# Experts convolution stage: new row split between TensorE and VectorE, more PSUM banks in flight, and an earlier gate for the next group

A Trainium2 kernel in raw Bass, reviewed for correctness before it was run.

## The reference

~~~python
import numpy as np
import jax
import jax.numpy as jnp
def _softmax(x, axis=-1):
    return jax.nn.softmax(x, axis=axis)
def _gelu(x):
    return jax.nn.gelu(x, approximate=True)
def _silu(x):
    return jax.nn.silu(x)
def _sigmoid(x):
    return jax.nn.sigmoid(x)
def _layernorm(x, axis=-1, eps=1e-05):
    m = jnp.mean(x, axis=axis, keepdims=True)
    v = jnp.var(x, axis=axis, keepdims=True)
    return (x - m) / jnp.sqrt(v + eps)
def _scatter_add(tgt, idx, src, axis=0):
    return tgt.at[idx].add(src)
def _segment_sum(src, seg, n):
    return jax.ops.segment_sum(src, seg, n)
kernel_name = 'mk_conv_preact_d2_conv_nchw64_r2_ae7098'
def setup_inputs(seed: int=0):
    np.random.seed(seed)
    _w = jnp.asarray
    def _rec_inputs():
        import jax
        import jax.numpy as jnp
        _gk = jax.random.key(seed)
        x = -0.0001329 + 0.9999 * jax.random.normal(jax.random.fold_in(_gk, 1), (32, 32, 96, 96), jnp.float32)
        return x
    x = _rec_inputs()
    def _L0_conv_setup():
        import jax, jax.numpy as jnp
        import numpy as np
        from jax import lax
        E, K = (6, 3)
        def _dwconv(x, w, b):
            y = lax.conv_general_dilated(x, w, window_strides=(1, 1), padding=[(1, 1), (1, 1)], dimension_numbers=('NCHW', 'OIHW', 'NCHW'), feature_group_count=w.shape[0])
            return y + b[None, :, None, None]
        def _gate(x, fc0_w, fc0_b, fc1_w, fc1_b):
            pooled = jnp.max(x, axis=(2, 3)) + jnp.mean(x, axis=(2, 3))
            g = jax.nn.leaky_relu(pooled @ fc1_w.T + fc1_b, 0.2)
            noise = jax.nn.softplus(pooled @ fc0_w.T + fc0_b)
            nz = (noise - noise.mean(axis=1, keepdims=True)) / jnp.std(noise, axis=1, ddof=1, keepdims=True)
            _, idx = lax.top_k(g + nz, K)
            b_rows = jnp.arange(g.shape[0])[:, None]
            mask = jnp.zeros_like(g).at[b_rows, idx].set(1.0)
            logits = jnp.where(mask > 0, g, -jnp.inf)
            return jax.nn.softmax(logits, axis=1)
        key = jax.random.key(seed)
        ks = jax.random.split(key, 9)
        B, C, H, W = (32, 32, 96, 96)
        return {'x': jax.random.normal(ks[0], (B, C, H, W), jnp.float32), 'fc0_w': jax.random.normal(ks[1], (E, C), jnp.float32) * 0.1, 'fc0_b': jax.random.normal(ks[2], (E,), jnp.float32) * 0.1, 'fc1_w': jax.random.normal(ks[3], (E, C), jnp.float32) * 0.1, 'fc1_b': jax.random.normal(ks[4], (E,), jnp.float32) * 0.1, 'w1': jax.random.normal(ks[5], (E, C, 1, 3, 3), jnp.float32) * 0.1, 'b1': jax.random.normal(ks[6], (E, C), jnp.float32) * 0.1, 'w2': jax.random.normal(ks[7], (E, C, 1, 3, 3), jnp.float32) * 0.1, 'b2': jax.random.normal(ks[8], (E, C), jnp.float32) * 0.1}
    _L0_conv_all = _L0_conv_setup()
    _L0_conv_in = {k: v for k, v in _L0_conv_all.items() if k in ('fc0_w', 'fc0_b', 'fc1_w', 'fc1_b', 'w1', 'b1', 'w2', 'b2')}
    del _L0_conv_all
    def _L1_conv_setup():
        import jax, jax.numpy as jnp
        import numpy as np
        P = 8
        def _forward(x, w_in, dw_k, fft_filter, w_out):
            b, c, H, W = x.shape
            x = jnp.einsum('oc,bchw->bohw', w_in, x)
            C2 = x.shape[1]
            xp = x.reshape(b, C2, H // P, P, W // P, P).transpose(0, 1, 2, 4, 3, 5)
            xf = jnp.fft.rfft2(xp.astype(jnp.float32)) * fft_filter
            xp = jnp.fft.irfft2(xf, s=(P, P))
            x = xp.transpose(0, 1, 2, 4, 3, 5).reshape(b, C2, H, W)
            y = jax.lax.conv_general_dilated(x, dw_k, window_strides=(1, 1), padding='SAME', dimension_numbers=('NCHW', 'OIHW', 'NCHW'), feature_group_count=C2)
            hid = C2 // 2
            x1, x2 = (y[:, :hid], y[:, hid:])
            g = jax.nn.gelu(x1, approximate=False) * x2
            return jnp.einsum('oc,bchw->bohw', w_out, g)
        key = jax.random.key(seed)
        k1, k2, k3, k4 = jax.random.split(key, 4)
        dim, hidden = (32, 85)
        h2 = hidden * 2
        x = jax.random.normal(k1, (4, dim, 128, 128), dtype=jnp.float32)
        w_in = jax.random.normal(k2, (h2, dim), dtype=jnp.float32) * 0.02
        dw_k = jax.random.normal(k3, (h2, 1, 3, 3), dtype=jnp.float32) * 0.02
        fft_filter = jnp.ones((h2, 1, 1, P, P // 2 + 1), dtype=jnp.float32)
        w_out = jax.random.normal(k4, (dim, hidden), dtype=jnp.float32) * 0.02
        return {'x': x, 'w_in': w_in, 'dw_k': dw_k, 'fft_filter': fft_filter, 'w_out': w_out}
    _L1_conv_all = _L1_conv_setup()
    _L1_conv_in = {k: v for k, v in _L1_conv_all.items() if k in ('w_in', 'dw_k', 'fft_filter', 'w_out')}
    del _L1_conv_all
    return {'x': x, 'L0_conv_fc0_w': _L0_conv_in['fc0_w'], 'L0_conv_fc0_b': _L0_conv_in['fc0_b'], 'L0_conv_fc1_w': _L0_conv_in['fc1_w'], 'L0_conv_fc1_b': _L0_conv_in['fc1_b'], 'L0_conv_w1': _L0_conv_in['w1'], 'L0_conv_b1': _L0_conv_in['b1'], 'L0_conv_w2': _L0_conv_in['w2'], 'L0_conv_b2': _L0_conv_in['b2'], 'L1_conv_w_in': _L1_conv_in['w_in'], 'L1_conv_dw_k': _L1_conv_in['dw_k'], 'L1_conv_fft_filter': _L1_conv_in['fft_filter'], 'L1_conv_w_out': _L1_conv_in['w_out']}
def reference(x, L0_conv_fc0_w, L0_conv_fc0_b, L0_conv_fc1_w, L0_conv_fc1_b, L0_conv_w1, L0_conv_b1, L0_conv_w2, L0_conv_b2, L1_conv_w_in, L1_conv_dw_k, L1_conv_fft_filter, L1_conv_w_out):
    import jax
    import jax.numpy as jnp
    def _L0_conv_ref(x, fc0_w, fc0_b, fc1_w, fc1_b, w1, b1, w2, b2):
        import jax, jax.numpy as jnp
        import numpy as np
        from jax import lax
        E, K = (6, 3)
        def _dwconv(x, w, b):
            y = lax.conv_general_dilated(x, w, window_strides=(1, 1), padding=[(1, 1), (1, 1)], dimension_numbers=('NCHW', 'OIHW', 'NCHW'), feature_group_count=w.shape[0])
            return y + b[None, :, None, None]
        def _gate(x, fc0_w, fc0_b, fc1_w, fc1_b):
            pooled = jnp.max(x, axis=(2, 3)) + jnp.mean(x, axis=(2, 3))
            g = jax.nn.leaky_relu(pooled @ fc1_w.T + fc1_b, 0.2)
            noise = jax.nn.softplus(pooled @ fc0_w.T + fc0_b)
            nz = (noise - noise.mean(axis=1, keepdims=True)) / jnp.std(noise, axis=1, ddof=1, keepdims=True)
            _, idx = lax.top_k(g + nz, K)
            b_rows = jnp.arange(g.shape[0])[:, None]
            mask = jnp.zeros_like(g).at[b_rows, idx].set(1.0)
            logits = jnp.where(mask > 0, g, -jnp.inf)
            return jax.nn.softmax(logits, axis=1)
        cof = _gate(x, fc0_w, fc0_b, fc1_w, fc1_b)
        out = jnp.zeros_like(x)
        for e in range(E):
            h = _dwconv(x, w1[e], b1[e])
            h = jax.nn.relu(h)
            h = _dwconv(h, w2[e], b2[e])
            out = out + cof[:, e][:, None, None, None] * h
        return out
    def _L1_conv_ref(x, w_in, dw_k, fft_filter, w_out):
        import jax, jax.numpy as jnp
        import numpy as np
        P = 8
        def _forward(x, w_in, dw_k, fft_filter, w_out):
            b, c, H, W = x.shape
            x = jnp.einsum('oc,bchw->bohw', w_in, x)
            C2 = x.shape[1]
            xp = x.reshape(b, C2, H // P, P, W // P, P).transpose(0, 1, 2, 4, 3, 5)
            xf = jnp.fft.rfft2(xp.astype(jnp.float32)) * fft_filter
            xp = jnp.fft.irfft2(xf, s=(P, P))
            x = xp.transpose(0, 1, 2, 4, 3, 5).reshape(b, C2, H, W)
            y = jax.lax.conv_general_dilated(x, dw_k, window_strides=(1, 1), padding='SAME', dimension_numbers=('NCHW', 'OIHW', 'NCHW'), feature_group_count=C2)
            hid = C2 // 2
            x1, x2 = (y[:, :hid], y[:, hid:])
            g = jax.nn.gelu(x1, approximate=False) * x2
            return jnp.einsum('oc,bchw->bohw', w_out, g)
        return _forward(x, w_in, dw_k, fft_filter, w_out)
    def _gn(v, G=32, eps=1e-05):
        B_, C_, H_, W_ = v.shape
        g = v.reshape(B_, G, C_ // G, H_, W_)
        m = jnp.mean(g, axis=(2, 3, 4), keepdims=True)
        s = jnp.var(g, axis=(2, 3, 4), keepdims=True)
        return ((g - m) / jnp.sqrt(s + eps)).reshape(v.shape)
    def _ln_c(v, eps=1e-06):
        m = jnp.mean(v, axis=1, keepdims=True)
        s = jnp.var(v, axis=1, keepdims=True)
        return (v - m) / jnp.sqrt(s + eps)
    def _ln_t(v, eps=1e-05):
        m = jnp.mean(v, axis=-1, keepdims=True)
        s = jnp.var(v, axis=-1, keepdims=True)
        return (v - m) / jnp.sqrt(s + eps)
    def _to_tokens(v):
        B_, C_, H_, W_ = v.shape
        return v.reshape(B_, C_, H_ * W_).transpose(0, 2, 1)
    def _from_tokens(t, like):
        B_, C_, H_, W_ = like.shape
        return t.transpose(0, 2, 1).reshape(B_, C_, H_, W_)
    x = x + _L0_conv_ref(_gn(x), L0_conv_fc0_w, L0_conv_fc0_b, L0_conv_fc1_w, L0_conv_fc1_b, L0_conv_w1, L0_conv_b1, L0_conv_w2, L0_conv_b2)
    x = x + _L1_conv_ref(_gn(x), L1_conv_w_in, L1_conv_dw_k, L1_conv_fft_filter, L1_conv_w_out)
    return x
_drawn_inputs = setup_inputs
def setup_inputs(seed=0):
    import zlib
    import numpy as np
    out = dict(_drawn_inputs(seed))
    spreads = {'L1_conv_fft_filter': (1.0, 0.6)}
    factors = {'L0_conv_fc0_w': 4.745,
     'L0_conv_fc1_b': 8.0,
     'L0_conv_b1': 4.307,
     'L1_conv_w_in': 8.0,
     'L1_conv_dw_k': 8.0,
     'L1_conv_w_out': 8.0}
    for name, (base, spread) in spreads.items():
        noise = np.random.default_rng([zlib.crc32(name.encode()), seed]).standard_normal(out[name].shape)
        drawn = base * np.exp(spread * noise) if base else spread * noise
        out[name] = jnp.asarray(drawn.astype(out[name].dtype))
    for name, factor in factors.items():
        out[name] = (out[name] * factor).astype(out[name].dtype)
    return out
~~~

## The kernel before

This version passed the check below.

Parts that the change does not touch are left out, as marked.

~~~python
from contextlib import ExitStack
import numpy as np
import concourse.bass as bass
from concourse import mybir
F32 = mybir.dt.float32
ALU = mybir.AluOpType
ACT = mybir.ActivationFunctionType
AX = mybir.AxisListType
P = 128
B, C, H, W = 32, 32, 96, 96
E, K = 6, 3
IMG = P // C
G = B // IMG
PX = H * W
WP = W + 2
HP = H + 2
TAPS = [(dy, dx) for dy in range(3) for dx in range(3)]
NT = len(TAPS)
GN_EPS = 1e-5
HID = 85
H2 = 2 * HID
T8 = 8
SR = T8
NS = H // SR
NPAIR = W // (2 * T8)
SPX = SR * W
NF = T8 // 2 + 1
def hartley_pairs():
    m = np.arange(T8)
    a = 2 * np.pi * ((m[:, None, None, None] * m[None, None, :, None]
                      + m[None, :, None, None] * m[None, None, None, :]) % T8) / T8
    cas = np.cos(a) + np.sin(a)
    full = np.zeros((T8, 2, T8, 2, T8, T8))
    for j in range(2):
        full[:, j, :, j] = cas
    return full.reshape(P, P).astype(np.float32)
def filter_spread():
    s = np.zeros((T8, NF, 2, T8, T8))
    for u in range(T8):
        for v in range(T8):
            mu = (-u) % T8
            if v in (0, T8 // 2):
                s[u, v, :, u, v] += 0.5
                s[mu, v, :, u, v] += 0.5
            elif v < T8 // 2:
                s[u, v, :, u, v] = 1.0
            else:
                s[mu, T8 - v, :, u, v] = 1.0
    return s.reshape(T8 * NF, P).astype(np.float32)
CH = 5
R1, R2 = 45, 35
N1, N2 = R1 // CH, R2 // CH
BN_ROWS = 4
NBN = H // BN_ROWS
GATE = ["veps", "negm", "rstd", "center", "pool1", "pool2", "pooled", "pmask", "logits", "z", "g", "nabs",
        "exp", "ln", "noise", "nsum", "nmean", "dev", "sq", "ss", "var", "istd", "score", "gt", "eq", "tie",
        "cmp", "rank", "hot", "gp", "gsel", "gmax", "nmax", "cexp", "csum", "crec", "cof", "bcast", "bc",
        "pr0", "pr1", "pr2", "wsel", "w1", "b1", "w2", "cb", "cbs", "bx"]
NG = len(GATE)
def experts_part(nc, x, fc0_w, fc0_b, fc1_w, fc1_b, w1, b1, w2, b2, x1, norm2):
    mask = nc.inline_tensor(np.kron(np.eye(IMG), np.ones((C, 1))).astype(np.float32), name="image_mask")
    mask_t = nc.inline_tensor(np.kron(np.eye(IMG), np.ones((1, C))).astype(np.float32), name="image_mask_t")
    tri_c = nc.inline_tensor(np.tile(np.tril(np.ones((E, E)), -1).reshape(1, E, E), (IMG, 1, 1)).astype(np.float32), name="lower_first")
    slot_c = nc.inline_tensor(np.tile(np.arange(K).reshape(1, K), (IMG, 1)).astype(np.float32), name="slot_numbers")
    eye_c = nc.inline_tensor(np.eye(P, dtype=np.float32), name="eye1")
    xg = x.rearrange("(g b) c h w -> g (b c) h w", b=IMG)
    x1g = x1.ap().rearrange("g p (h w) -> g p h w", h=H)
    with ExitStack() as ctx:
        def sb(name, shape):
            return ctx.enter_context(nc.sbuf_tensor(name, shape, F32))
        def sem(name):
            return ctx.enter_context(nc.semaphore(name))
        X = [sb(f"x_pad{q}", [P, HP, WP]) for q in range(2)]
        Hd = [sb(f"hidden{s}", [P, HP, WP]) for s in range(K)]
        diag = [sb(f"diag{q}", [P, NT, P]) for q in range(2)]
        ident = sb("ident", [P, P])
        wall = sb("wall", [P, E, 20])
        fc = sb("fc", [P, 2 * E])
        fcb = sb("fcb", [IMG, 2 * E])
        m4 = sb("m4", [P, IMG])
        m4t = sb("m4t", [IMG, P])
        tri = sb("tri", [IMG, E, E])
        slots = sb("slots", [IMG, K])
        mhalf = sb("mhalf", [P, 1])
        bn = sb("bn", [P, NBN, 6])
        bn1 = sb("bn1", [P, NBN, 6])
        mv = sb("mv", [P, 2])
        mv1 = sb("mv1", [P, 2])
# ... lines 89 to 93 left out
        R = sb("R", [IMG, K * E + K])
        bc = sb("bc", [P, K * E + K])
        prod = sb("prod", [P, K, 20, E])
        wsel = sb("wsel", [P, K, 20])
        w1c = [sb(f"w1c{q}", [P, K, NT]) for q in range(2)]
        w2c = [sb(f"w2c{q}", [P, K, NT]) for q in range(2)]
        b1c = [sb(f"b1c{q}", [P, K]) for q in range(2)]
        cb = sb("cb", [P, K + 1])
        bxc = [sb(f"bxc{q}", [P, 1]) for q in range(2)]
        ps = [ctx.enter_context(nc.psum_tensor(f"ps{i}", [P, 512], F32)) for i in range(8)]
        VEPS, NEGM, RSTD, MX, SUMC, P1, P2, PL, PM = 0, 1, 2, 3, 4, 5, 6, 7, 8
# ... lines 105 to 110 left out
        PE_G = K * N1 + K + 0
# ... lines 112 to 117 left out
        s_bns = sem("x_stats")
        s_gate = sem("gate_steps")
        s_pl = sem("gate_logits")
        s_diag = sem("diag_built")
        s_pe = sem("pe_units")
        s_ev = sem("c1_pe_evacuated")
        s_tap0 = sem("c1_tap0")
        s_tap1 = sem("c1_taps")
        s_relu = sem("c1_relu")
        s_xb = sem("x_biased")
        s_tap2 = sem("c2_taps")
        s_add = sem("c2_pe_added")
        s_b2 = sem("x1_stats")
        block = ctx.enter_context(nc.Block())
        inner = lambda t, r0, r1: t[:, 1 + r0:1 + r1, 1:1 + W]
        shifted = lambda t, r0, r1, k: t[:, r0 + TAPS[k][0]:r1 + TAPS[k][0], TAPS[k][1]:TAPS[k][1] + W]
        gate_at = lambda g, name: g * NG + GATE.index(name) + 1
        at = lambda g, per, n: g * per + (per + n)
        NCONST = 5 + 7 * IMG + IMG
        def groups(eng, body):
            with eng.Fori(0, G // 2 - 1) as i:
                for q in range(2):
                    body(i * 2 + q, i, q, True)
            for q in range(2):
                body(G - 2 + q, G // 2 - 1, q, q == 0)
        @block.sync
        def _(sp):
# ... lines 145 to 149 left out
            for h in range(2):
                sp.dma_start(inner(X[0], 48 * h, 48 * h + 48), xg[0][:, 48 * h:48 * h + 48]).then_inc(s_x[0], 16)
            cdma(m4[:, :], mask.ap())
            cdma(m4t[:, :], mask_t.ap())
            cdma(tri[:, :, :], tri_c.ap())
            cdma(slots[:, :], slot_c.ap())
            cdma(ident[:, :], eye_c.ap())
            with nc.allow_non_contiguous_dma(reason="small weight tables, once"):
                for b in range(IMG):
# ... lines 159 to 166 left out
                    cdma(fcb[b:b + 1, E:2 * E], fc0_b.rearrange("(a e) -> a e", a=1))
            def body(g, i, q, more):
                if more:
                    sp.wait_ge(s_set, 2)
                    sp.wait_ge(s_st[1 - q], i * 16 + (16 + 16 * q))
                    for h in range(2):
                        sp.dma_start(inner(X[1 - q], 48 * h, 48 * h + 48),
                                     xg[g + 1][:, 48 * h:48 * h + 48]).then_inc(s_x[1 - q], 16)
                sp.wait_ge(s_add, at(g, N2, N2))
                sp.wait_ge(s_tap2, at(g, K * NT, K * NT))
                sp.dma_start(x1g[g], inner(X[q], 0, H)).then_inc(s_st[q], 16)
                sp.wait_ge(s_b2, at(g, B2_G, B2_G))
                sp.dma_start(norm2.ap()[g], st2[:, :]).then_inc(s_n2, 16)
            groups(sp, body)
            for q in range(2):
                sp.wait_ge(s_st[q], (G // 2 + 1) * 16)
            sp.wait_ge(s_n2, (G + 1) * 16)
        @block.gpsimd
        def _(pool):
            pool.sem_inc(s_diag, 2 * K)
            nc.gpsimd.memset(X[0][:, :, :], 0.0).then_inc(s_set, 1)
            nc.gpsimd.memset(X[1][:, :, :], 0.0).then_inc(s_set, 1)
            nc.gpsimd.memset(mhalf[:, :], -0.5).then_inc(s_set, 1)
            for s in range(K):
                nc.gpsimd.memset(Hd[s][:, :, :], 0.0).then_inc(s_set, 1)
            pool.wait_ge(s_const, 16 * NCONST)
            pool.wait_ge(s_set, 3)
            def rstd(gi):
                pool.wait_ge(s_gate, gate_at(gi, "negm"))
                nc.gpsimd.tensor_tensor(c1(RSTD), c1(VEPS), mhalf[:, :], ALU.pow).then_inc(s_gate, 1)
            def istd_(gi):
                pool.wait_ge(s_gate, gate_at(gi, "var"))
                nc.gpsimd.tensor_tensor(istd, var, mhalf[0:IMG, :], ALU.pow).then_inc(s_gate, 1)
            rstd(0)
            istd_(0)
            def body(g, i, q, more):
                for k in range(2 * K):
                    n = k - 2
                    if n < 0:
                        pool.wait_ge(s_gate, g * NG + NG)
                        pool.wait_ge(s_pe, g * PE_G + (PE_G + n + 1))
                    else:
                        pool.wait_ge(s_pe, at(g, PE_G, (n + 1) * N1 if n < K else K * N1 + n - K + 1))
                    wt = (w1c if k < K else w2c)[q][:, k % K, :]
                    nc.gpsimd.tensor_tensor(diag[k % 2][:, :, :],
                                            ident[:, :].unsqueeze(1).broadcast_to([P, NT, P]),
                                            wt.unsqueeze(2).broadcast_to([P, NT, P]), ALU.mult).then_inc(s_diag, 1)
                    if k == K and more:
                        rstd(g + 1)
                if more:
                    istd_(g + 1)
                pool.wait_ge(s_b2, at(g, B2_G, NBN + 2))
                nc.gpsimd.tensor_tensor(v1[:, 1:2], v1[:, 0:1], mhalf[:, :], ALU.pow).then_inc(s_b2, 1)
            groups(pool, body)
        @block.scalar
        def _(act):
            act.sem_inc(s_ev, K * N1)
            act.sem_inc(s_tap0, K)
            act.sem_inc(s_relu, K)
            act.sem_inc(s_xb, 1)
            def center(gi, q):
                act.wait_ge(s_gate, gate_at(gi, "rstd"))
                act.wait_ge(s_bns, gi * (NBN + 2) + (NBN + 2))
                nc.scalar.activation(inner(X[q], 0, H), inner(X[q], 0, H), ACT.Identity,
                                     bias=c1(NEGM), accum_out=c1(SUMC)).then_inc(s_gate, 1)
            def gate_noise(gi):
                act.wait_ge(s_gate, gate_at(gi, "nabs"))
                nc.scalar.activation(ex[:, 0:E], na[:, 0:E], ACT.Exp).then_inc(s_gate, 1)
                act.wait_ge(s_gate, gate_at(gi, "exp"))
                nc.scalar.activation(ln[:, 0:E], ex[:, 0:E], ACT.Ln, bias=1.0).then_inc(s_gate, 1)
            def gate_softmax(gi):
                act.wait_ge(s_gate, gate_at(gi, "nmax"))
                nc.scalar.activation(cexp, gsel, ACT.Exp, bias=nmax).then_inc(s_gate, 1)
            act.wait_ge(s_set, 3 + K)
            center(0, 0)
            gate_noise(0)
            gate_softmax(0)
            def body(g, i, q, more):
                act.wait_ge(s_gate, g * NG + NG)
                for s in range(K):
                    act.wait_ge(s_tap2, g * (K * NT) + (s + 1) * NT)
                    act.wait_ge(s_pe, g * PE_G + (K * N1 + s + 1))
                    nc.scalar.activation(inner(Hd[s], R1, H), shifted(X[q], R1, H, 0), ACT.Identity,
                                         scale=w1c[q][:, s, 0:1], bias=b1c[q][:, s:s + 1]).then_inc(s_tap0, 1)
                for s in range(K):
                    for n in range(N1):
                        u = s * N1 + n
                        act.wait_ge(s_pe, at(g, PE_G, u + 1))
                        nc.scalar.activation(inner(Hd[s], n * CH, n * CH + CH),
                                             ps[u % 2][:, 0:CH * W].rearrange("p (h w) -> p h w", h=CH),
                                             ACT.Relu, bias=b1c[q][:, s:s + 1]).then_inc(s_ev, 1)
                    act.wait_ge(s_tap1, at(g, K * (NT - 1), (s + 1) * (NT - 1)))
                    nc.scalar.activation(inner(Hd[s], R1, H), inner(Hd[s], R1, H), ACT.Relu).then_inc(s_relu, 1)
                nc.scalar.activation(inner(X[q], R2, H), inner(X[q], R2, H), ACT.Identity,
                                     bias=bxc[q][:, :]).then_inc(s_xb, 1)
                if more:
                    center(g + 1, 1 - q)
                    gate_noise(g + 1)
                    gate_softmax(g + 1)
            groups(act, body)
        @block.tensor
        def _(pe):
            pe.sem_inc(s_pe, PE_G)
            def logits(gi):
                pe.wait_ge(s_gate, gate_at(gi, "pmask"))
                nc.tensor.matmul(ps[7][0:IMG, 0:2 * E], c1(PM, IMG), fc[:, :], start=True, stop=True).then_inc(s_gate, 1)
            def spread(gi):
                pe.wait_ge(s_gate, gate_at(gi, "cof"))
                nc.tensor.matmul(ps[7][:, 32:32 + K * E + K], m4t[:, :], R[:, :], start=True, stop=True).then_inc(s_gate, 1)
            pe.wait_ge(s_const, 16 * NCONST)
            logits(0)
            spread(0)
            def body(g, i, q, more):
                for s in range(K):
                    pe.wait_ge(s_diag, at(g, 2 * K, s + 1))
                    for n in range(N1):
                        u = s * N1 + n
                        if u < 2:
                            pe.wait_ge(s_add, g * N2 + N2)
                        else:
                            pe.wait_ge(s_ev, at(g, K * N1, u - 1))
                        for k in range(NT):
                            last = nc.tensor.matmul(ps[u % 2][:, 0:CH * W], diag[s % 2][:, k, :],
                                                    shifted(X[q], n * CH, n * CH + CH, k),
                                                    start=(k == 0), stop=(k == NT - 1))
                        last.then_inc(s_pe, 1)
                for s in range(K):
                    pe.wait_ge(s_diag, at(g, 2 * K, K + s + 1))
                    pe.wait_ge(s_ev, at(g, K * N1, K * N1))
                    for n in range(N2):
                        for k in range(NT):
                            last = nc.tensor.matmul(ps[n][:, 0:CH * W], diag[(K + s) % 2][:, k, :],
                                                    shifted(Hd[s], n * CH, n * CH + CH, k),
                                                    start=(s == 0 and k == 0), stop=(s == K - 1 and k == NT - 1))
                    last.then_inc(s_pe, 1)
                    if more and s == 0:
                        logits(g + 1)
                    if more and s == 1:
                        spread(g + 1)
            groups(pe, body)
        @block.vector
        def _(dve):
            dve.sem_inc(s_tap1, K * (NT - 1))
            dve.sem_inc(s_tap2, K * NT)
            dve.sem_inc(s_add, N2)
            dve.sem_inc(s_b2, B2_G)
            def stats(gi, li, q):
                dve.wait_ge(s_x[q], li * 32 + 32)
                base = gi * (NBN + 2)
                for n in range(NBN):
                    nc.vector.bn_stats(bn[:, n, :], inner(X[q], n * BN_ROWS, (n + 1) * BN_ROWS)).then_inc(s_bns, 1)
                nc.vector.tensor_reduce(c1(MX), inner(X[q], 0, H), axis=AX.XY, op=ALU.max).then_inc(s_bns, 1)
                dve.wait_ge(s_bns, base + NBN)
                nc.vector.tensor_copy(c1(14), m4[:, 0:1])
                nc.vector.bn_aggr(mv[:, :], bn[:, :, :].rearrange("p n s -> p (n s)")).then_inc(s_bns, 1)
                dve.wait_ge(s_bns, base + (NBN + 2))
            def step(gi, name, prev, ins):
                dve.wait_ge(s_gate, gate_at(gi, prev))
                ins().then_inc(s_gate, 1)
            def gate_norm(gi):
                nc.vector.tensor_scalar(c1(VEPS), mv[:, 1:2], GN_EPS, None, ALU.add).then_inc(s_gate, 1)
                nc.vector.tensor_scalar(c1(NEGM), mv[:, 0:1], -1.0, None, ALU.mult).then_inc(s_gate, 1)
            TS, TT, STT = nc.vector.tensor_scalar, nc.vector.tensor_tensor, nc.vector.scalar_tensor_tensor
            RED = nc.vector.tensor_reduce
            def gate_pool(gi):
                step(gi, "pool1", "center", lambda: STT(c1(P1), c1(MX), c1(NEGM), c1(RSTD), ALU.add, ALU.mult))
                step(gi, "pool2", "pool1", lambda: STT(c1(P2), c1(SUMC), 1.0 / PX, c1(RSTD), ALU.mult, ALU.mult))
                step(gi, "pooled", "pool2", lambda: TT(c1(PL), c1(P1), c1(P2), ALU.add))
                step(gi, "pmask", "pooled", lambda: TS(c1(PM, IMG), m4[:, :], c1(PL), None, ALU.mult))
            def gate_choose(gi):
                z0, z6 = z[:, 0:E], z[:, E:2 * E]
                gate, noise, minus = g_[:, 0:E], noi[:, 0:E], na[:, 0:E]
                gt, eq = sq6[:, 0], sq6[:, 1]
                other = lambda t: t.unsqueeze(1).broadcast_to([IMG, E, E])
                own = lambda t: t.unsqueeze(2).broadcast_to([IMG, E, E])
                hot = R[:, 0:K * E].rearrange("p (s e) -> p s e", s=K)
                gp3 = gp.rearrange("p (s e) -> p s e", s=K)
                step(gi, "z", "logits", lambda: TT(z[:, :], ps[7][0:IMG, 0:2 * E], fcb[:, :], ALU.add))
                step(gi, "g", "z", lambda: STT(gate, z0, 0.2, z0, ALU.mult, ALU.max))
                step(gi, "nabs", "z", lambda: STT(minus, z6, -1.0, z6, ALU.mult, ALU.min))
                step(gi, "noise", "ln", lambda: STT(noise, z6, 0.0, ln[:, 0:E], ALU.max, ALU.add))
                step(gi, "nsum", "noise", lambda: RED(nsum, noise, axis=AX.X, op=ALU.add))
                step(gi, "nmean", "nsum", lambda: TS(nmean, nsum, -1.0 / E, None, ALU.mult))
                step(gi, "dev", "nmean", lambda: TS(dev, noise, nmean, None, ALU.add))
                step(gi, "sq", "dev", lambda: TT(sq, dev, dev, ALU.mult))
                step(gi, "ss", "sq", lambda: RED(ss, sq, axis=AX.X, op=ALU.add))
                step(gi, "var", "ss", lambda: TS(var, ss, 1.0 / (E - 1), None, ALU.mult))
                step(gi, "score", "istd", lambda: STT(sc, dev, istd, gate, ALU.mult, ALU.add))
                step(gi, "gt", "score", lambda: TT(gt, other(sc), own(sc), ALU.is_gt))
                step(gi, "eq", "score", lambda: TT(eq, other(sc), own(sc), ALU.is_equal))
                step(gi, "tie", "eq", lambda: TT(eq, eq, tri[:, :, :], ALU.mult))
                step(gi, "cmp", "tie", lambda: TT(gt, gt, eq, ALU.add))
                step(gi, "rank", "cmp", lambda: RED(rank, gt, axis=AX.X, op=ALU.add))
                step(gi, "hot", "rank", lambda: TT(hot, rank.unsqueeze(1).broadcast_to([IMG, K, E]),
                                                   slots[:, :].unsqueeze(2).broadcast_to([IMG, K, E]), ALU.is_equal))
                step(gi, "gp", "hot", lambda: TT(gp3, hot, gate.unsqueeze(1).broadcast_to([IMG, K, E]), ALU.mult))
                step(gi, "gsel", "gp", lambda: RED(gsel, gp3, axis=AX.X, op=ALU.add))
                step(gi, "gmax", "gsel", lambda: RED(gmax, gsel, axis=AX.X, op=ALU.max))
                step(gi, "nmax", "gmax", lambda: TS(nmax, gmax, -1.0, None, ALU.mult))
                step(gi, "csum", "cexp", lambda: RED(csum, cexp, axis=AX.X, op=ALU.add))
                step(gi, "crec", "csum", lambda: nc.vector.reciprocal(crec, csum))
                step(gi, "cof", "crec", lambda: TS(R[:, K * E:K * E + K], cexp, crec, None, ALU.mult))
            def gate_weights(gi, q):
                step(gi, "bc", "bcast", lambda: nc.vector.tensor_copy(bc[:, :], ps[7][:, 32:32 + K * E + K]))
                for s in range(K):
                    step(gi, f"pr{s}", "bc", lambda: TT(
                        prod[:, s], wall[:, :, :].rearrange("p e t -> p t e"),
                        bc[:, s * E:(s + 1) * E].unsqueeze(1).broadcast_to([P, 20, E]), ALU.mult))
                step(gi, "wsel", "pr2", lambda: RED(wsel[:, :, :].rearrange("p s t -> p (s t)"),
                                                    prod[:, :, :, :].rearrange("p s t e -> p (s t) e"),
                                                    axis=AX.X, op=ALU.add))
                cof = bc[:, K * E:K * E + K]
                step(gi, "w1", "wsel", lambda: TS(w1c[q][:, :, :], wsel[:, :, 0:9], c1(RSTD), None, ALU.mult))
                step(gi, "b1", "wsel", lambda: nc.vector.tensor_copy(b1c[q][:, :], wsel[:, :, 18]))
                step(gi, "w2", "wsel", lambda: TT(w2c[q][:, :, :], wsel[:, :, 9:18],
                                                  cof.unsqueeze(2).broadcast_to([P, K, NT]), ALU.mult))
                step(gi, "cb", "wsel", lambda: TT(cb[:, 0:K], wsel[:, :, 19], cof, ALU.mult))
                step(gi, "cbs", "cb", lambda: RED(cb[:, K:K + 1], cb[:, 0:K], axis=AX.X, op=ALU.add))
                step(gi, "bx", "cbs", lambda: TT(bxc[q][:, :], cb[:, K:K + 1], c1(NEGM), ALU.subtract))
            dve.wait_ge(s_const, 16 * NCONST)
            stats(0, 0, 0)
            gate_norm(0)
            gate_pool(0)
            gate_choose(0)
            gate_weights(0, 0)
            def body(g, i, q, more):
                for s in range(K):
                    for k in range(1, NT):
                        if k == 1:
                            dve.wait_ge(s_tap0, at(g, K, s + 1))
                        else:
                            dve.wait_ge(s_tap1, at(g, K * (NT - 1), s * (NT - 1) + k - 1))
                        STT(inner(Hd[s], R1, H), shifted(X[q], R1, H, k), w1c[q][:, s, k:k + 1],
                            inner(Hd[s], R1, H), ALU.mult, ALU.add).then_inc(s_tap1, 1)
                if more:
                    dve.wait_ge(s_gate, g * NG + NG)
                    stats(g + 1, i + q, 1 - q)
                    gate_norm(g + 1)
                dve.wait_ge(s_xb, at(g, 1, 1))
                for s in range(K):
                    dve.wait_ge(s_relu, at(g, K, s + 1))
                    dve.wait_ge(s_ev, at(g, K * N1, (s + 1) * N1))
                    for k in range(NT):
                        if (s, k) != (0, 0):
                            dve.wait_ge(s_tap2, at(g, K * NT, s * NT + k))
                        STT(inner(X[q], R2, H), shifted(Hd[s], R2, H, k), w2c[q][:, s, k:k + 1],
                            inner(X[q], R2, H), ALU.mult, ALU.add).then_inc(s_tap2, 1)
                        if more and (s, k) == (0, 3):
                            gate_pool(g + 1)
                        if more and (s, k) == (1, 5):
                            gate_choose(g + 1)
                        if more and (s, k) == (2, 4):
                            gate_weights(g + 1, 1 - q)
                dve.wait_ge(s_pe, at(g, PE_G, PE_G))
                for n in range(N2):
                    r = (n * CH, n * CH + CH)
                    STT(inner(X[q], *r), ps[n][:, 0:CH * W].rearrange("p (h w) -> p h w", h=CH), bxc[q][:, :],
                        inner(X[q], *r), ALU.add, ALU.add).then_inc(s_add, 1)
                dve.wait_ge(s_add, at(g, N2, N2))
                dve.wait_ge(s_tap2, at(g, K * NT, K * NT))
                dve.wait_ge(s_b2, g * B2_G + B2_G)
                for n in range(NBN):
                    nc.vector.bn_stats(bn1[:, n, :], inner(X[q], n * BN_ROWS, (n + 1) * BN_ROWS)).then_inc(s_b2, 1)
                dve.wait_ge(s_b2, at(g, B2_G, NBN))
                nc.vector.tensor_copy(c1(13), m4[:, 0:1])
                nc.vector.bn_aggr(mv1[:, :], bn1[:, :, :].rearrange("p n s -> p (n s)")).then_inc(s_b2, 1)
                dve.wait_ge(s_b2, at(g, B2_G, NBN + 1))
                TS(v1[:, 0:1], mv1[:, 1:2], GN_EPS, None, ALU.add).then_inc(s_b2, 1)
                dve.wait_ge(s_b2, at(g, B2_G, NBN + 3))
                dve.wait_ge(s_n2, g * 16 + 16)
                nc.vector.tensor_copy(st2[:, 0:1], v1[:, 1:2]).then_inc(s_b2, 1)
                STT(st2[:, 1:2], mv1[:, 0:1], -1.0, v1[:, 1:2], ALU.mult, ALU.mult).then_inc(s_b2, 1)
            groups(dve, body)
L_W, L_I, L_C, L_O = 1, 2, 3, 4
HALF = SPX // 2
HP3 = NPAIR // 2
UNITS = [(0, 1), (1, 1), (2, 1), (3, 1), (3, 0), (2, 0), (0, 0), (1, 0)]
PE_CONV = [(0, 0), (0, 4), (1, 0), (1, 4), (2, 0)]
DVE_CONV = [[(0, 1, 0, 8), (1, 1, 0, 8)], [(2, 1, 0, 8), (3, 1, 0, 8)], [(3, 0, 0, 8), (2, 0, 4, 4)]]
NPC = len(PE_CONV)
NTAP = sum(len(p) for p in DVE_CONV) * (NT - 1)
DVE_GELU = [u for p in DVE_CONV for u in p if u[1] == 0]
NW = 3
def filter_part(nc, x1, norm2, w_in, dw_k, filt, w_out, out):
    cas = hartley_pairs()
    cas_c = nc.inline_tensor(cas, name="hartley")
    back_c = nc.inline_tensor(np.ascontiguousarray(cas.T) / (T8 * T8), name="hartley_back")
    spread_c = nc.inline_tensor(filter_spread(), name="filter_spread")
# ... lines 455 to 457 left out
    with ExitStack() as ctx:
        def sb(name, shape):
            return ctx.enter_context(nc.sbuf_tensor(name, shape, F32))
        def sem(name):
            return ctx.enter_context(nc.semaphore(name))
        win = [sb(f"window{i}", [HID, IMG, 2, SR + 2, WP]) for i in range(NW)]
        Y = [sb(f"spectrum{i}", [P, NPAIR, IMG, H2]) for i in range(2)]
# ... lines 465 to 476 left out
        filt_s = sb("filter", [P, H2])
        dg = sb("conv_diag", [HID, 2, NT, HID])
        dw = sb("conv_taps", [HID, 2, NT])
        wo = sb("w_out_t", [HID, C])
        spr = sb("spread", [T8 * NF, P])
        wn = sb("w_in_rows", [HID, 2, IMG, C])
        fn = sb("filter_rows", [HID, 2, T8 * NF])
        fT = sb("filter_t", [T8 * NF, H2])
        won = sb("w_out_rows", [C, HID])
        pX = ctx.enter_context(nc.psum_tensor("pX", [P, 512], F32))
        pC = ctx.enter_context(nc.psum_tensor("pC", [P, 512], F32))
        pW = ctx.enter_context(nc.psum_tensor("pW", [P, 2, 512], F32))
        pI = [ctx.enter_context(nc.psum_tensor(f"pI{i}", [P, 1024], F32)) for i in range(2)]
# ... lines 490 to 517 left out
        NC = 4 + IMG + 3
        PEEL = L_O + 2
# ... lines 520 to 524 left out
        def slots(eng, body):
            def slot(g, s, last):
                def strip(lag):
                    n = s - lag
                    if (isinstance(g, int) and g == 0 and not last and n < 0) or (last and n >= NS):
                        return None
                    return (g * NS + n, n % NS, g + n // NS)
# ... lines 532 to 537 left out
            for s in range(PEEL, L_O + NS):
                slot(G - 1, s, True)
        def conv_ready(eng, k, ks, kg, j):
            if ks == NS - 1:
# ... lines 542 to 601 left out
        def _(act):
            A = nc.scalar.activation
            def body(strip):
                sT, sI, sC = strip(0), strip(L_I), strip(L_C)
                if sT is not None:
# ... lines 607 to 611 left out
                    A(xn[:, :, :].rearrange("p q (r c) -> p q r c", r=SR),
                      xs[ks % 2][:, :].rearrange("p (r q c) -> p q r c", r=SR, q=NPAIR), ACT.Identity,
                      scale=nrm[:, 0:1], bias=nrm[:, 1:2]).then_inc(s_xn, 1)
                def fill(j):
                    if sI is None:
# ... lines 617 to 620 left out
                    if j == 0:
                        need(act, s_cp, (k - 1) * NPC)
                        need(act, s_tp, (k - 1) * NTAP)
                        if isinstance(k, int) and k < NS:
                            need(act, s_z, NZ0)
                    p4 = pI[j % 2][0:HID, 0:SPX].rearrange("p (q r c) -> p q r c", q=NPAIR, r=SR)
# ... lines 627 to 681 left out
            slots(act, body)
        @block.tensor
        def _(pe):
            MM = nc.tensor.matmul
            pe.wait_ge(s_c, 16 * NC)
            for h in range(2):
                nc.tensor.transpose(pW[:, h, 0:HID], wn[:, h].rearrange("p b c -> p (b c)"), ident[0:HID, 0:HID])
            for h in range(2):
                nc.tensor.transpose(pI[0][0:T8 * NF, h * HID:(h + 1) * HID], fn[:, h, :], ident[0:HID, 0:HID])
            nc.tensor.transpose(pC[0:HID, 0:C], won[:, :], ident[0:C, 0:C]).then_inc(s_sp, 1)
            pe.wait_ge(s_sv, 1)
            MM(pI[1][:, 0:H2], spr[:, :], fT[:, :], start=True, stop=True).then_inc(s_sp, 1)
            pe.wait_ge(s_sv, 2)
            def body(strip):
                sT, sW, sI, sC, sO = (strip(n) for n in (0, L_W, L_I, L_C, L_O))
                def back_to_pixels(j):
# ... lines 698 to 704 left out
                    for q in range(NPAIR):
                        last = MM(pI[j % 2][0:HID, q * P:(q + 1) * P], Y[ks % 2][:, q, b, h * HID:(h + 1) * HID],
                                  back[:, :], start=True, stop=True)
                    last.then_inc(s_I, 1)
                def w_in_pair(q):
                    if sW is None:
# ... lines 711 to 715 left out
                    for i in range(2):
                        last = MM(pW[:, i, 0:2 * H2], Xh[ks % 2][:, q * P:(q + 1) * P],
                                  wbig[:, 2 * i:2 * i + 2, :].rearrange("p b h -> p (b h)"), start=True, stop=True)
                    last.then_inc(s_W, 1)
                def transposes(c):
                    if sT is None:
# ... lines 722 to 729 left out
                    for j in range(HP3):
                        q = c * HP3 + j
                        last = nc.tensor.transpose(pX[:, j * P:(j + 1) * P], xn[:, q, :], ident[:, :])
                    last.then_inc(s_T, 1)
                def transform(c):
                    if sT is None:
# ... lines 736 to 741 left out
                    for j in range(HP3):
                        q = c * HP3 + j
                        last = MM(pX[:, j * P:(j + 1) * P], xT[:, q * P:(q + 1) * P], cas_s[:, :], start=True, stop=True)
                    last.then_inc(s_D, 1)
                def conv(c):
                    if sC is None:
# ... lines 748 to 751 left out
                    need(pe, s_gp, k * NPC + c)
                    for tap in range(NT):
                        last = MM(pC[0:HID, 0:HALF], dg[:, 0, tap, :], tap_rows(ks % NW, b, 0, r0, 4, tap),
                                  start=(tap == 0), stop=(tap == NT - 1))
                    last.then_inc(s_cp, 1)
                def w_out_half(c):
                    if sO is None:
# ... lines 759 to 768 left out
                    for b in range(IMG):
                        last = MM(pX[C * b:C * b + C, 0:HALF], wo[:, :], g1[ks % 2][:, b, c * HALF:(c + 1) * HALF],
                                  start=True, stop=True)
                    last.then_inc(s_O, 1)
                for j in range(NPAIR):
                    back_to_pixels(j)
# ... lines 775 to 778 left out
            slots(pe, body)
        @block.vector
        def _(dve):
            TT, STT = nc.vector.tensor_tensor, nc.vector.scalar_tensor_tensor
            dve.wait_ge(s_c, 16 * NC)
            for h in range(2):
                TT(dg[:, h], ident[0:HID, 0:HID].unsqueeze(1).broadcast_to([HID, NT, HID]),
                   dw[:, h, :].unsqueeze(2).broadcast_to([HID, NT, HID]), ALU.mult)
            dve.wait_ge(s_sp, 1)
            nc.vector.tensor_copy(fT[:, :], pI[0][0:T8 * NF, 0:H2]).then_inc(s_sv, 1)
            nc.vector.tensor_copy(wo[:, :], pC[0:HID, 0:C])
            dve.wait_ge(s_z, NZ0)
            for b in range(IMG):
                r = slice(C * b, C * b + C)
                nc.vector.tensor_copy(wbig[r, b, :].rearrange("p (t h) -> p t h", t=2), pW[r, :, 0:HID])
            dve.wait_ge(s_sp, 2)
            nc.vector.tensor_copy(filt_s[:, :], pI[1][:, 0:H2]).then_inc(s_sv, 1)
            dve.wait_ge(s_sv, 2)
            def body(strip):
# ... lines 798 to 816 left out
                def taps(a, z):
# ... lines 818 to 820 left out
                    for n in range(a, z):
                        p, r = divmod(n, 2 * (NT - 1))
                        tap, m = r // 2 + 1, r % 2
                        b, h, r0, rows = DVE_CONV[p][m]
# ... lines 825 to 844 left out
_INS = ["x", "L0_conv_fc0_w", "L0_conv_fc0_b", "L0_conv_fc1_w", "L0_conv_fc1_b", "L0_conv_w1", "L0_conv_b1",
        "L0_conv_w2", "L0_conv_b2", "L1_conv_w_in", "L1_conv_dw_k", "L1_conv_fft_filter", "L1_conv_w_out"]
def build(nc, x, fc0_w, fc0_b, fc1_w, fc1_b, w1, b1, w2, b2, w_in, dw_k, filt, w_out, out):
    x1 = nc.dram_tensor("x1", [G, P, PX], F32, kind="Internal")
    norm2 = nc.dram_tensor("norm2", [G, P, 2], F32, kind="Internal")
    experts_part(nc, x, fc0_w, fc0_b, fc1_w, fc1_b, w1, b1, w2, b2, x1, norm2)
    filter_part(nc, x1, norm2, w_in, dw_k, filt, w_out, out)
def kernel(**inputs):
# ... lines 853 to 858 left out
    for name in _INS:
        a = _np.ascontiguousarray(inputs[name])
        arrays[f"in_{name}_dram"] = a
        args.append(nc.dram_tensor(f"in_{name}_dram", a.shape, _mybir.dt.from_np(a.dtype), kind="ExternalInput").ap())
    out = nc.dram_tensor("out_0_dram", (B, C, H, W), F32, kind="ExternalOutput").ap()
# ... lines 864 to 867 left out
~~~

## The change

The change rebalances both 3x3 convolutions of the experts stage by giving TensorE 40 rows of each and VectorE the other 56. The first convolution now rotates over six PSUM banks instead of two, and each bank is released by its own `s_add` or `s_ev` count, so TensorE runs further ahead of the ScalarE evacuation. The next group's statistics, centering, gate and weight selection move into the first convolution, so the next group's weights are ready before the second convolution starts. Bank 7 is shared in time between the gate matmuls and the eighth chunk of the second convolution.

~~~diff
--- before.py
+++ after.py
@@ -47,10 +47,11 @@
             else:
                 s[mu, T8 - v, :, u, v] = 1.0
     return s.reshape(T8 * NF, P).astype(np.float32)
 CH = 5
-R1, R2 = 45, 35
+R1, R2 = 40, 40
 N1, N2 = R1 // CH, R2 // CH
+NB1 = 6
 BN_ROWS = 4
 NBN = H // BN_ROWS
 GATE = ["veps", "negm", "rstd", "center", "pool1", "pool2", "pooled", "pmask", "logits", "z", "g", "nabs",
         "exp", "ln", "noise", "nsum", "nmean", "dev", "sq", "ss", "var", "istd", "score", "gt", "eq", "tie",
@@ -212,10 +213,9 @@
                                             ident[:, :].unsqueeze(1).broadcast_to([P, NT, P]),
                                             wt.unsqueeze(2).broadcast_to([P, NT, P]), ALU.mult).then_inc(s_diag, 1)
                     if k == K and more:
                         rstd(g + 1)
-                if more:
-                    istd_(g + 1)
+                        istd_(g + 1)
                 pool.wait_ge(s_b2, at(g, B2_G, NBN + 2))
                 nc.gpsimd.tensor_tensor(v1[:, 1:2], v1[:, 0:1], mhalf[:, :], ALU.pow).then_inc(s_b2, 1)
             groups(pool, body)
         @block.scalar
@@ -252,18 +252,20 @@
                     for n in range(N1):
                         u = s * N1 + n
                         act.wait_ge(s_pe, at(g, PE_G, u + 1))
                         nc.scalar.activation(inner(Hd[s], n * CH, n * CH + CH),
-                                             ps[u % 2][:, 0:CH * W].rearrange("p (h w) -> p h w", h=CH),
+                                             ps[u % NB1][:, 0:CH * W].rearrange("p (h w) -> p h w", h=CH),
                                              ACT.Relu, bias=b1c[q][:, s:s + 1]).then_inc(s_ev, 1)
+                        if more and (s, n) == (2, 1):
+                            center(g + 1, 1 - q)
+                        if more and (s, n) == (2, 4):
+                            gate_noise(g + 1)
+                            gate_softmax(g + 1)
                     act.wait_ge(s_tap1, at(g, K * (NT - 1), (s + 1) * (NT - 1)))
+                    if s == K - 1:
+                        nc.scalar.activation(inner(X[q], R2, H), inner(X[q], R2, H), ACT.Identity,
+                                             bias=bxc[q][:, :]).then_inc(s_xb, 1)
                     nc.scalar.activation(inner(Hd[s], R1, H), inner(Hd[s], R1, H), ACT.Relu).then_inc(s_relu, 1)
-                nc.scalar.activation(inner(X[q], R2, H), inner(X[q], R2, H), ACT.Identity,
-                                     bias=bxc[q][:, :]).then_inc(s_xb, 1)
-                if more:
-                    center(g + 1, 1 - q)
-                    gate_noise(g + 1)
-                    gate_softmax(g + 1)
             groups(act, body)
         @block.tensor
         def _(pe):
             pe.sem_inc(s_pe, PE_G)
@@ -271,26 +273,33 @@
                 pe.wait_ge(s_gate, gate_at(gi, "pmask"))
                 nc.tensor.matmul(ps[7][0:IMG, 0:2 * E], c1(PM, IMG), fc[:, :], start=True, stop=True).then_inc(s_gate, 1)
             def spread(gi):
                 pe.wait_ge(s_gate, gate_at(gi, "cof"))
-                nc.tensor.matmul(ps[7][:, 32:32 + K * E + K], m4t[:, :], R[:, :], start=True, stop=True).then_inc(s_gate, 1)
+                nc.tensor.matmul(ps[7][:, 0:K * E + K], m4t[:, :], R[:, :], start=True, stop=True).then_inc(s_gate, 1)
             pe.wait_ge(s_const, 16 * NCONST)
             logits(0)
             spread(0)
             def body(g, i, q, more):
                 for s in range(K):
                     pe.wait_ge(s_diag, at(g, 2 * K, s + 1))
                     for n in range(N1):
                         u = s * N1 + n
-                        if u < 2:
-                            pe.wait_ge(s_add, g * N2 + N2)
+                        if u < NB1:
+                            pe.wait_ge(s_add, g * N2 + (u + 1))
                         else:
-                            pe.wait_ge(s_ev, at(g, K * N1, u - 1))
+                            pe.wait_ge(s_ev, at(g, K * N1, u - NB1 + 1))
                         for k in range(NT):
-                            last = nc.tensor.matmul(ps[u % 2][:, 0:CH * W], diag[s % 2][:, k, :],
+                            last = nc.tensor.matmul(ps[u % NB1][:, 0:CH * W], diag[s % 2][:, k, :],
                                                     shifted(X[q], n * CH, n * CH + CH, k),
                                                     start=(k == 0), stop=(k == NT - 1))
                         last.then_inc(s_pe, 1)
+                        if more and (s, n) == (2, 2):
+                            pe.wait_ge(s_add, g * N2 + N2)
+                            logits(g + 1)
+                        if more and (s, n) == (2, N1 - 1):
+                            spread(g + 1)
+                if more:
+                    pe.wait_ge(s_gate, gate_at(g + 1, "bc"))
                 for s in range(K):
                     pe.wait_ge(s_diag, at(g, 2 * K, K + s + 1))
                     pe.wait_ge(s_ev, at(g, K * N1, K * N1))
                     for n in range(N2):
@@ -298,12 +307,8 @@
                             last = nc.tensor.matmul(ps[n][:, 0:CH * W], diag[(K + s) % 2][:, k, :],
                                                     shifted(Hd[s], n * CH, n * CH + CH, k),
                                                     start=(s == 0 and k == 0), stop=(s == K - 1 and k == NT - 1))
                     last.then_inc(s_pe, 1)
-                    if more and s == 0:
-                        logits(g + 1)
-                    if more and s == 1:
-                        spread(g + 1)
             groups(pe, body)
         @block.vector
         def _(dve):
             dve.sem_inc(s_tap1, K * (NT - 1))
@@ -366,9 +371,9 @@
                 step(gi, "csum", "cexp", lambda: RED(csum, cexp, axis=AX.X, op=ALU.add))
                 step(gi, "crec", "csum", lambda: nc.vector.reciprocal(crec, csum))
                 step(gi, "cof", "crec", lambda: TS(R[:, K * E:K * E + K], cexp, crec, None, ALU.mult))
             def gate_weights(gi, q):
-                step(gi, "bc", "bcast", lambda: nc.vector.tensor_copy(bc[:, :], ps[7][:, 32:32 + K * E + K]))
+                step(gi, "bc", "bcast", lambda: nc.vector.tensor_copy(bc[:, :], ps[7][:, 0:K * E + K]))
                 for s in range(K):
                     step(gi, f"pr{s}", "bc", lambda: TT(
                         prod[:, s], wall[:, :, :].rearrange("p e t -> p t e"),
                         bc[:, s * E:(s + 1) * E].unsqueeze(1).broadcast_to([P, 20, E]), ALU.mult))
@@ -397,12 +402,18 @@
                         else:
                             dve.wait_ge(s_tap1, at(g, K * (NT - 1), s * (NT - 1) + k - 1))
                         STT(inner(Hd[s], R1, H), shifted(X[q], R1, H, k), w1c[q][:, s, k:k + 1],
                             inner(Hd[s], R1, H), ALU.mult, ALU.add).then_inc(s_tap1, 1)
+                        if more and (s, k) == (1, NT - 1):
+                            dve.wait_ge(s_gate, g * NG + NG)
+                            stats(g + 1, i + q, 1 - q)
+                            gate_norm(g + 1)
+                        if more and (s, k) == (2, 3):
+                            gate_pool(g + 1)
+                        if more and (s, k) == (2, 5):
+                            gate_choose(g + 1)
                 if more:
-                    dve.wait_ge(s_gate, g * NG + NG)
-                    stats(g + 1, i + q, 1 - q)
-                    gate_norm(g + 1)
+                    gate_weights(g + 1, 1 - q)
                 dve.wait_ge(s_xb, at(g, 1, 1))
                 for s in range(K):
                     dve.wait_ge(s_relu, at(g, K, s + 1))
                     dve.wait_ge(s_ev, at(g, K * N1, (s + 1) * N1))
@@ -410,14 +421,8 @@
                         if (s, k) != (0, 0):
                             dve.wait_ge(s_tap2, at(g, K * NT, s * NT + k))
                         STT(inner(X[q], R2, H), shifted(Hd[s], R2, H, k), w2c[q][:, s, k:k + 1],
                             inner(X[q], R2, H), ALU.mult, ALU.add).then_inc(s_tap2, 1)
-                        if more and (s, k) == (0, 3):
-                            gate_pool(g + 1)
-                        if more and (s, k) == (1, 5):
-                            gate_choose(g + 1)
-                        if more and (s, k) == (2, 4):
-                            gate_weights(g + 1, 1 - q)
                 dve.wait_ge(s_pe, at(g, PE_G, PE_G))
                 for n in range(N2):
                     r = (n * CH, n * CH + CH)
                     STT(inner(X[q], *r), ps[n][:, 0:CH * W].rearrange("p (h w) -> p h w", h=CH), bxc[q][:, :],
~~~

## The check

The check is the build for the chip, then a run in the instruction-level simulator with its race detector on. The run must end, and the outputs must be finite and agree with the reference within bounds. The ways it can end:

A. it passes
B. a data race: two accesses to the same memory (SBUF, PSUM or DRAM) that nothing orders, a PSUM bank conflict among them
C. a semaphore race: a wait that different increments can meet, or an increment or clear that is not ordered with a wait and can change what the wait sees
D. deadlock or hang: instructions wait on each other for ever, whether the build finds the cycle, the simulator stops, or the run times out
E. NaN or inf turns up in an output or on the way
F. wrong values: finite, but they differ from the reference by more than the check allows
G. a read of memory that was never written or still holds another tile's data, or an access out of bounds
H. the build refuses the kernel: no space, an operand or instruction that the hardware rules do not allow, or a check of the builder such as low-precision accumulation
I. the chip stops the program with an error

## The review, before the run

**Rows of `Hd` across the split (least trusted).** `inner(Hd[s], R1, H)` is `t[:, 1 + r0:1 + r1, ...]`, so with `R1 = 40` it covers padded rows 41 to 96. ScalarE tap 0, eight VectorE taps and a final ScalarE Relu (`s_relu`) write these rows. The evacuated TensorE part is padded rows 1 to 40, counted by `s_ev`.

The second convolution on TensorE reads `shifted(Hd[s], n * CH, n * CH + CH, k)`. For n = 7 and dy = 2 that is `t[:, 37:42]`, which includes padded row 41, the first row of the VectorE part. With the old 45/35 split the last row read was 36 and the VectorE part began at 46, so `s_ev` alone was enough. With 40/40 the halo crosses the split.

What orders TensorE after the Relu of row 41? TensorE waits on `s_diag` and on `pe.wait_ge(s_ev, at(g, K * N1, K * N1))`; it never waits on `s_relu`.
- For s = 0 and 1 the Relu precedes the s = 2 evacuations in ScalarE order, so the full `s_ev` count covers it.
- For s = 2 the Relu is issued after the last evacuation, after the `s_tap1` wait and after the moved `s_xb` activation. No wait covers it.
- The new `gate_at(g + 1, "bc")` wait orders VectorE's (2, 8) tap before TensorE, but not the ScalarE Relu that follows.
- In the last group `more` is false, so even VectorE's in-place taps on `Hd[2]` are unordered against the TensorE read.
- `s_diag` for k = 5 comes from Pool, which waits on `s_pe` only.

Timing probably lands the Relu first, since two passes of 72 matmuls stand before s = 2. The values may therefore be right, but nothing orders the pair.

**Rows of `X`.** The moved bias writes padded rows 41 to 96, and TensorE's first convolution reads up to row 41. ScalarE has by then waited for all 24 units through `s_pe`, and for VectorE's reads through `s_tap1`. Safe.

**Conv1 banks.** Units u < 6 wait for `g * N2 + (u + 1)`, which is the previous group's add of bank u because `s_add` starts at N2. Later units wait for evacuation u − 6. Safe.

**Banks 6 and 7.** TensorE waits for all eight adds before `logits`. In the last group the Pool chain (`s_b2`, then the next `s_diag`) already implies those adds. `z` reads bank 7 before `cof`, `cof` comes before `spread`, and the `bc` wait protects the copy from conv2. Overlapping columns 0:12 and 0:21 are ordered by the gate chain. Safe.

**Deadlock.**
- Pool reaches `rstd` after 16 units, and VectorE runs `stats` after (1, 8).
- ScalarE centers after unit 17, `gate_pool` follows, and TensorE issues `logits` after unit 18.
- TensorE needs only evacuations up to (2, 1) to finish unit 23, so ScalarE can reach `gate_noise` at (2, 4).
- `istd_` blocks Pool before k = 4, but `var` needs `logits` and `gate_noise`, and neither needs k = 4. `spread` follows `cof`, then `bc`, then conv2.
- VectorE finishes (2, 8) before `gate_weights`, so ScalarE's `s_tap1` wait can end. No cycle.

**Semaphore counts.** `PE_G = 27` matches 24 + 3 increments. `s_add` counts 8 and `s_ev` counts 24 per group. `s_gate` still rises in `GATE` order.

**Double-buffered weights and loads.** `w1c`, `w2c`, `b1c`, `bxc` of parity 1 − q had their last readers in group g − 1, ordered through `s_pe`, `s_ev` and `s_xb`, and for VectorE's own reads through `s_tap1`, `s_tap2` and `s_add`. The load of `X[1 - q]` waits on `s_st` and, through sync's program order, on `s_b2`.

**Shapes, space, numerics.** 5 × 96 = 480 columns fit a bank, no new SBUF is used, and the arithmetic is unchanged.

Chances: A 7%, B 85%, C 2%, D 2%, E 0.5%, F 2%, G 0.5%, H 0.5%, I 0.5%.

Forecast: B

## The result

The version failed with a data race.

~~~text
RaceCondition: Single-core race (core 0)
READ(hidden2) without proper synchronization with prior op WRITE(hidden2) which is Activation instruction #39, but this READ is only synchronized with Activation instructions through #37.
Prior Instruction I-543 : ACT Activation out=[dt.float32@hidden2_set+4019:[[9604, 128], [98, 56], [1, 96]]] in=[dt.float32@hidden2_set+4019:[[9604, 128], [98, 56], [1, 96]], 0, 1, 0] func=ActivationFunctionType.Relu  update:S[c1_relu]++1
Current Instruction I-1408 :  PE Matmult out=[dt.float32@ps7_set:[[512, 128], [1, 480]]] in=[dt.float32@hidden2_set+3626:[[9604, 128], [98, 5], [1, 96]], dt.float32@diag1_set+768:[[1152, 128], [1, 128]]] start_tensor_calc=False stop_tensor_calc=False tile_size=(128, 128) tile_position=(0, 0) 
Prior Instruction Traceback:
  File 
~~~

## The repair

A later version passed the same check. Against the failing version:

~~~diff
--- before.py
+++ after.py
@@ -297,18 +297,20 @@
                             logits(g + 1)
                         if more and (s, n) == (2, N1 - 1):
                             spread(g + 1)
                 if more:
                     pe.wait_ge(s_gate, gate_at(g + 1, "bc"))
                 for s in range(K):
                     pe.wait_ge(s_diag, at(g, 2 * K, K + s + 1))
                     pe.wait_ge(s_ev, at(g, K * N1, K * N1))
                     for n in range(N2):
+                        if n * CH + CH + 1 > R1 and (n - 1) * CH + CH + 1 <= R1:
+                            pe.wait_ge(s_relu, at(g, K, s + 1))
                         for k in range(NT):
                             last = nc.tensor.matmul(ps[n][:, 0:CH * W], diag[(K + s) % 2][:, k, :],
                                                     shifted(Hd[s], n * CH, n * CH + CH, k),
                                                     start=(s == 0 and k == 0), stop=(s == K - 1 and k == NT - 1))
                     last.then_inc(s_pe, 1)
             groups(pe, body)
         @block.vector
         def _(dve):
             dve.sem_inc(s_tap1, K * (NT - 1))
~~~

## Why

The fault is a row overlap created by the constants `R1, R2 = 40, 40`, together with a TensorE wait that did not change.

**What is written.** `inner(Hd[s], R1, H)` with `R1 = 40` covers padded rows 41 to 96. With `WP = 98`, it starts at element 41 × 98 + 1 = 4019. That is the output `hidden2_set+4019` of the Relu in the message, 56 rows of 96.

**What is read.** The second convolution reads `shifted(Hd[s], n * CH, n * CH + CH, k)`. For n = 7 and tap 6, (dy, dx) = (2, 0), the rows are 37 to 41 and the start is 37 × 98 = 3626. That is the message's input `hidden2_set+3626`. The other operands agree:
- `ps7_set` is n = 7.
- `diag1_set` is `(K + s) % 2 = 1` for s = 2.
- Offset 768 is 6 × 128, tap 6.

Taps 0 to 5 of n = 7 stop at row 40, and n = 6 stops at row 36, so this is the first read of row 41 in that pass.

**What orders them.** Before s = 2, TensorE waits on `s_diag` and on `pe.wait_ge(s_ev, at(g, K * N1, K * N1))`. The last `s_ev` increment comes from the last evacuation. Counting activations in ScalarE's code order through the first body:
- 4 before the body, then 3 for tap 0.
- 8 evacuations and 1 Relu, twice.
- For s = 2, 8 evacuations plus 4 for the next group's center, noise and softmax.

The total is 37. The moved `s_xb` activation is 38 and the Relu of `Hd[2]` is 39. This matches "Activation instruction #39" and "only synchronized with Activation instructions through #37", if the tool counts activations from one. The Relus for s = 0 and 1 come before #37, so the full `s_ev` count already covers them.

In the earlier version the last row read was `R2 + 1 = 36` and the VectorE part began at `R1 + 1 = 46`. No wait on `s_relu` was needed then.

**The repair.** It adds `pe.wait_ge(s_relu, at(g, K, s + 1))` under a condition on n. For n = 7 the condition is 41 > 40 and 36 <= 40, which is true. For n = 0 to 6 it is false. The value is right: `s_relu` starts at K, rises by K per group, and the s-th Relu of group g brings it to 3g + 3 + s + 1.

ScalarE issues that Relu only after its `s_tap1` wait for all eight VectorE taps of s. The single wait therefore orders the tap-0 write, the VectorE taps and the Relu before the read. This also covers the last group, where no `bc` wait exists. It is a cure: it adds the missing order rather than hiding the report. For s = 0 and 1 it adds no order that `s_ev` did not already give.

The repair leaves the six-bank rotation, the bank 7 sharing, the earlier gate and the moved `s_xb` activation as they were. The repaired version passes with them, so they are not the cause. The move put one more activation between #37 and the Relu, but the Relu was already issued after the last evacuation.

**Not settled.** The report does not say whether the read would have met old bytes. It names only the ScalarE Relu. The unordered VectorE taps in the last group follow from the code, not from a report.

## On a chip

The missing order is real on a chip: the Trainium skill's architecture page says engines run independently and that unsynchronised access to the same memory is a real hazard, so a TensorE that arrived early would use row 41 before the Relu or, in the last group, between VectorE taps. Whether timing would ever let that happen is not shown; in groups with the `bc` wait, 213 matmuls of the second convolution (72 + 72 + 63 + 6) precede the flagged read, while two ScalarE activations stand between the last evacuation and the end of the Relu.

## The review in hindsight

The review named the pair the tool reported. The deciding step was turning both slices into padded rows, which includded padded row 41 in the read: `t[:, 37:42]` against rows 41 to 96. It then asked which wait covered the Relu for each s. Separating s = 0 and 1, covered by ScalarE's order before the last evacuation, from s = 2 placed the fault exactly where the tool found it.

It also tested the new `bc` wait as a possible rescue. It saw that this orders the VectorE taps but not the ScalarE Relu that follows.

One weak spot is "Timing probably lands the Relu first". The reason given, two passes of 72 matmuls, is applied to every group. In the last group there is no `bc` wait, so up to eight in-place VectorE taps over 56 rows may still be running when TensorE starts. No rates were set against each other there. The forecast did not rest on that sentence.

## What to carry to other kernels

When a stencil's rows are split between engines, compute the first and last row each consumer reads, halo included, and the first and last row each other producer writes. Here the old split needed no TensorE wait on `s_relu` because `R2 + 1` was below `R1 + 1`. When such constants move, check for every producer of the rows now read that a wait counts its last write, directly or through another engine's wait, not just an earlier instruction on the same engine. Do it for the last pass and for the peeled last group separately, because later work or guarded waits can cover the others.
